# A change to a kernel

A Trainium2 kernel in raw Bass. Each change is traced through the code before it is run; then its result is given, and at the end why.

## The inputs

From the reference program:

~~~python
kernel_name = 'mk_lm_tower_d4_tok_ids512_r4_46eee4'
~~~

The reference program's inputs, by name, type and shape:

~~~text
x: int32 [2, 1024]
L0_tok_feature_table: float32 [121, 37]
L0_tok_special_embed: float32 [4, 128]
L0_tok_W1: float32 [37, 64]
L0_tok_b1: float32 [64]
L0_tok_W2: float32 [64, 128]
L0_tok_b2: float32 [128]
L0_attn_Wq: float32 [128, 128]
L0_attn_bq: float32 [128]
L0_attn_Wk: float32 [128, 128]
L0_attn_bk: float32 [128]
L0_attn_Wv: float32 [128, 128]
L0_attn_bv: float32 [128]
L0_ffn_fc1_w: float32 [512, 128]
L0_ffn_fc1_b: float32 [512]
L0_ffn_fc2_w: float32 [64, 512]
L0_ffn_fc2_b: float32 [64]
L1_attn_w_attn: float32 [128, 1544]
L1_attn_w_proj: float32 [512, 128]
L1_ffn_ln_g: float32 [128]
L1_ffn_ln_b: float32 [128]
L1_ffn_w_r: float32 [8, 128]
L1_ffn_b_r: float32 [8]
L1_ffn_W1: float32 [8, 128, 512]
L1_ffn_b1: float32 [8, 512]
L1_ffn_W2: float32 [8, 512, 128]
L1_ffn_b2: float32 [8, 128]
L2_attn_w_qkv: float32 [384, 128]
L2_attn_w_proj: float32 [128, 128]
L2_attn_b_proj: float32 [128]
L2_ffn_pos_w: float32 [128, 1, 3]
L2_ffn_pos_b: float32 [128]
L2_ffn_qkv_w: float32 [384, 128]
L2_ffn_qkv_b: float32 [384]
L2_ffn_wo_w: float32 [128, 128]
L2_ffn_wo_b: float32 [128]
L3_attn_Lambda_re: float32 [64]
L3_attn_Lambda_im: float32 [64]
L3_attn_B: float32 [64, 128, 2]
L3_attn_C: float32 [128, 64, 2]
L3_attn_D: float32 [128]
L3_attn_log_step: float32 [64]
L3_ffn_gate_w: float32 [128, 16]
L3_ffn_gate_b: float32 [16]
L3_ffn_shared_w1: float32 [128, 192]
L3_ffn_shared_b1: float32 [192]
L3_ffn_shared_w2: float32 [96, 128]
L3_ffn_shared_b2: float32 [128]
L3_ffn_shared_act: float32 [5]
L3_ffn_expert_w1: float32 [16, 128, 192]
L3_ffn_expert_b1: float32 [16, 192]
L3_ffn_expert_w2: float32 [16, 96, 128]
L3_ffn_expert_b2: float32 [16, 128]
L3_ffn_expert_act: float32 [16, 5]
~~~

## The kernel

This version passes the check below. Parts that the changes do not touch are left out, as marked.

~~~python
from contextlib import ExitStack
import numpy as np
import concourse.bass as bass
from concourse import mybir
F32 = mybir.dt.float32
I32 = mybir.dt.int32
ACT = mybir.ActivationFunctionType
ALU = mybir.AluOpType
AX = mybir.AxisListType
P = 128
D = 128
B = 2
S = 1024
# ... lines 14 to 19 left out
BANK = 512
# ... lines 21 to 76 left out
def layernorm(nc, m, name, src, dst, dstT, gain=None, shift=None, loaded=None, fetch=None, pad=None):
    with ExitStack() as ctx:
# ... lines 79 to 121 left out
        def _(pe):
            spin(pe, m, ps[:, 3, :], 8)
            for t in range(TILES):
                pe.wait_ge(normed, t + 1)
                ins = pe.transpose(ps[:, t // 4, (t % 4) * P:(t % 4 + 1) * P], dst[:, t, :], m.ident)
                if t % 4 == 3:
                    ins.then_inc(turned, 1)
                    if t < TILES - 4:
                        spin(pe, m, ps[:, 3, :], 1)
# ... lines 131 to 141 left out
def stage_l0_tables(nc, m, w):
    with ExitStack() as ctx:
# ... lines 144 to 161 left out
        ps_a, ps_e, ps_q, ps_k, ps_v, ps_s, ps_f, ps_t = (
# ... lines 163 to 218 left out
        def _(pe):
# ... lines 220 to 248 left out
            for b in range(B):
                pe.matmul(ps_s[0:VOC, b * VOC:(b + 1) * VOC], qT[:, :], kT[:, :], start=True, stop=False)
                ins = pe.matmul(ps_s[0:VOC, b * VOC:(b + 1) * VOC], m.one[0:VOC, 0:VOC], diag[:, b, :], start=False, stop=True)
# ... lines 252 to 267 left out
            pe.matmul(ps_s[:, :], m.interp, m.fc1T[:, :, :].rearrange("p c d -> p (c d)"), start=True, stop=True).then_inc(w1f_ready, 1)
# ... lines 269 to 281 left out
        def _(act):
# ... lines 283 to 313 left out
            for b in range(B):
                act.activation(prob[:, b, :], ps_s[0:VOC, b * VOC:(b + 1) * VOC], ACT.Exp, bias=nmx[:, b:b + 1],
# ... lines 316 to 321 left out
            act.activation(m.w1f[:, :], ps_s[:, :], ACT.Copy)
# ... lines 323 to 356 left out
        def _(dve):
# ... lines 358 to 410 left out
            dve.tensor_reduce(mx[:, :], ps_s[0:VOC, 0:B * VOC].rearrange("p (b v) -> p b v", b=B), AX.X, ALU.max).then_inc(max_step, 1)
# ... lines 412 to 438 left out
def stage_l0_ffn(nc, m, w):
    NP = N // 2
    with ExitStack() as ctx:
# ... lines 442 to 449 left out
        ps_s = ctx.enter_context(nc.psum_tensor("l0f_ps_s", [P, 2, BANK], F32))
        ps_h = ctx.enter_context(nc.psum_tensor("l0f_ps_h", [P, 2, BANK], F32))
        ps_c = ctx.enter_context(nc.psum_tensor("l0f_ps_c", [P, 2, BANK], F32))
        ps_o = ctx.enter_context(nc.psum_tensor("l0f_ps_o", [P, 2, BANK], F32))
# ... lines 454 to 462 left out
        turn_banks = [ps_h[:, 0, :], ps_h[:, 1, :], ps_s[:, 0, :], ps_s[:, 1, :]]
        block = ctx.enter_context(nc.Block())
        @block.tensor
        def _(pe):
# ... lines 467 to 474 left out
            for b in range(B):
                pe.matmul(ps_s[:, b, :], m.table_x[:, b, :], m.pairhot[:, b * BANK:(b + 1) * BANK], start=True,
# ... lines 477 to 485 left out
            pe.transpose(ps_s[:, 0, 0:ST], ssm.bbar[:, 0, :], m.ident[0:ST, 0:ST])
            pe.transpose(ps_s[:, 0, ST:P], ssm.bbar[:, 1, :], m.ident[0:ST, 0:ST]).then_inc(bbar_turned, 1)
# ... lines 488 to 498 left out
            for t in range(TILES):
# ... lines 500 to 503 left out
                out = ps_o[:, g % 2, (t % 4) * P:(t % 4 + 1) * P]
# ... lines 505 to 518 left out
        def _(act):
            for b in range(B):
                act.wait_ge(pairs_summed, b + 1)
                act.activation(sT[:, b * BANK:(b + 1) * BANK], ps_s[:, b, :], ACT.Copy).then_inc(pairs_copied, 1)
# ... lines 523 to 528 left out
            act.activation(ssm.w1[:, :], ps_s[:, 0, 0:P], ACT.Copy)
            act.activation(ssm.w2[:, 0:ST], ps_s[:, 0, ST:2 * ST], ACT.Copy)
            act.activation(ssm.w2[:, ST:P], ps_s[:, 0, 0:ST], ACT.Copy, scale=-1.0).then_inc(bbar_in, 1)
# ... lines 532 to 541 left out
        def _(dve):
# ... lines 543 to 608 left out
            for g in range(GROUPS):
                dve.wait_ge(out_ready, g + 1)
                dve.tensor_copy(m.h[:, 4 * g:4 * g + 4, :], ps_o[:, g % 2, :].rearrange("p (t d) -> p t d", t=4)).then_inc(out_done, 1)
# ... lines 612 to 713 left out
TH, TW = 8, 16
# ... lines 715 to 747 left out
def topk_attend(nc, m, r):
    SC = float(D) ** -0.5
    PAIR, FIRST, AHEAD = 2 * TH, 8, 4
    KEPT = 4
    nc.disable_value_cache = True
    with ExitStack() as ctx:
# ... lines 754 to 765 left out
        rden = sb("rden", [P, TH])
        accT, o, oT, out = sb("accT", [P, 2 * P]), sb("o", [P, D]), sb("oT", [P, D]), sb("out", [P, D])
        prime = sb("prime", [P, 1])
        ps_s = ctx.enter_context(nc.psum_tensor("ta_ps_s", [P, 2, S], F32))
        ps_t = ctx.enter_context(nc.psum_tensor("ta_ps_t", [P, S], F32))
        ps_o = ctx.enter_context(nc.psum_tensor("ta_ps_o", [P, BANK], F32))
        ps_p = ctx.enter_context(nc.psum_tensor("ta_ps_p", [P, BANK], F32))
        proj_ready, proj_done, q_in, v_in = sem("proj_ready"), sem("proj_done"), sem("q_in"), sem("v_in")
        late_ready, late_done, late_v_ready, late_v_done = sem("late_ready"), sem("late_done"), sem("late_v_ready"), sem("late_v_done")
        max_done = [sem("first_max"), sem("second_max")]
        s_ready, s_free, first_out, left_ready, left_exp, kept, turned, exT_in = (
            sem(x) for x in ("s_ready", "s_free", "first_out", "left_ready", "left_exp", "kept", "turned", "exT_in"))
        acc_out, acc_turned, accT_in, shifted, rden_ready = (
            sem(x) for x in ("acc_out", "acc_turned", "accT_in", "shifted", "rden_ready"))
        values_done, o_ready, o_turned, oT_in, out_ready, out_in, out_used = (
            sem(x) for x in ("values_done", "o_ready", "o_turned", "oT_in", "out_ready", "out_in", "out_used"))
        b_ready, b_in, conv_step, q_first, v_ready, v_done = (
            sem(x) for x in ("b_ready", "b_in", "conv_step", "q_first", "v_ready", "v_done"))
        block = ctx.enter_context(nc.Block())
        PAIRS = TILES // 2
        def place(eng, pair):
            at = Core()
            at.pair, at.item0, at.tile0 = pair, pair * PAIR, pair * 2
            at.key0 = [(pair + k) // (PAIRS // B) * S for k in range(2)]
            if not isinstance(pair, int):
                at.item0, at.tile0 = eng.snap(at.item0), eng.snap(at.tile0)
                if eng is nc.tensor:
                    at.key0 = [eng.snap(x) for x in at.key0]
            return at
        def steps(eng, step):
            for i in range(FIRST):
                step(place(eng, 0), i, False)
            with eng.Fori(0, PAIRS - 1) as pair:
                at = place(eng, pair)
                for i in range(FIRST, PAIR + FIRST):
                    step(at, i, False)
            for i in range(FIRST, PAIR + FIRST):
                step(place(eng, PAIRS - 1), i, True)
        def projected(seq, k):
            kind, grp, half = [(0, 0, 0), (1, 0, 0), (1, 0, 1), (0, 1, 0), (1, 1, 0), (1, 1, 1), (0, 0, 1), (0, 1, 1)][k]
            tokens = slice(seq * S + half * BANK, seq * S + (half + 1) * BANK)
            return kind, grp, tokens
        start_banks = [ps_t[:, 0:BANK], ps_t[:, BANK:2 * BANK], ps_o[:, :], ps_p[:, :]]
        @block.tensor
        def _(pe):
            def project(seq, k, bank):
                kind, grp, tokens = projected(seq, k)
                return pe.matmul(bank, r.wpad[:, kind, grp, :], r.xc[:, tokens], start=True, stop=True)
            def logits(at, i, begin=False):
                h, odd, n = i % TH, (i // TH) % 2, at.item0 + i
                grp = h // 4
                if begin:
                    pe.wait_ge(q_first, 1)
                elif h == 0:
                    pe.wait_ge(q_in, at.tile0 + (i // TH + 1))
                pe.wait_ge(s_free, n + 1)
                for half in range(2):
                    ins = pe.matmul(ps_s[:, i % 2, half * BANK:(half + 1) * BANK], qz[:, odd, h, :],
                                    kT[:, grp, bass.ds(at.key0[i // PAIR] + half * BANK, BANK)], start=True, stop=True)
                ins.then_inc(s_ready, 1)
            def step(at, i, last):
                h, n = i % TH, at.item0 + i
                if i < FIRST:
                    if i >= 1:
                        pe.wait_ge(late_done, i)
                    project(1, i, ps_p[:, :]).then_inc(late_ready, 1)
                if i >= TH and h == 2:
                    tile = at.tile0 + (i // TH - 1)
                    pe.wait_ge(acc_out, tile + 2)
                    pe.wait_ge(out_used, tile + 1)
                    for grp in range(2):
                        ins = pe.transpose(ps_p[:, grp * P:(grp + 1) * P], acc[:, grp, :], m.ident)
                    ins.then_inc(acc_turned, 1)
                if i >= TH and h == 5:
                    tile = at.tile0 + (i // TH - 1)
                    pe.wait_ge(o_ready, tile + 1)
                    pe.transpose(ps_p[:, 0:P], o[:, :], m.ident).then_inc(o_turned, 1)
                if i >= TH and h == 6:
                    tile = at.tile0 + (i // TH - 1)
                    pe.wait_ge(oT_in, tile + 1)
# ... lines 846 to 851 stand in the diff
                    for j in range(CH):
                        ins = pe.transpose(ps_t[:, j * P:(j + 1) * P], ex[:, i % 4, j * P:(j + 1) * P], m.ident)
                    ins.then_inc(turned, 1)
                if i < FIRST and i % 2 == 0:
                    if i >= 2:
                        pe.wait_ge(late_v_done, i // 2)
                    for k in range(2):
                        t, out = slice(S + (i + k) * P, S + (i + k + 1) * P), ps_o[:, (2 + k) * P:(3 + k) * P]
                        ins = pe.matmul(out, r.xc[:, t], m.wqkv3[:, 2, :], start=True, stop=True)
                    ins.then_inc(late_v_ready, 1)
                if i + AHEAD < PAIR or not last:
                    logits(at, i + AHEAD)
                if i < PAIR or not last:
                    if i % PAIR == 0:
                        pe.wait_ge(v_in, at.pair + (i // PAIR + 2))
                    if h % 4 == 3:
                        pe.wait_ge(exT_in, n + 1)
                        if h == 3:
                            pe.wait_ge(acc_out, at.tile0 + (i // TH + 1))
                        grp = h // 4
                        for j in range(CH):
                            for q in range(4):
                                ins = pe.matmul(ps_o[32 * q:32 * q + 2 * TW, grp * P:(grp + 1) * P], vseq[:, j, 4 * grp + q, :],
                                                exT[(i - 3 + q) % 8][:, j, :], start=(j == 0), stop=(j == CH - 1))
                    if h == TH - 1:
                        ins.then_inc(values_done, 1)
                if i == FIRST - 1:
                    pe.wait_ge(late_done, FIRST)
            def project_first(k):
                project(0, k, start_banks[k % 4]).then_inc(proj_ready, 1)
            for n in range(4):
                pe.matmul(ps_p[:, n:n + 1], r.brow[0:1, n // 2, n % 2, :], m.one[0:1, 0:1], start=True, stop=True)
            pe.matmul(ps_p[0:1, P:2 * P], r.bv[:, :], m.wo[:, :], start=True, stop=True).then_inc(b_ready, 1)
            spin(pe, m, ps_s[:, 0, 0:BANK], 4)
            pe.wait_ge(conv_step, 3)
            for k in range(3):
                project_first(k)
            pe.wait_ge(b_in, 2)
            project_first(3)
            pe.wait_ge(proj_done, 3)
            for i in range(2):
                logits(place(pe, 0), i, True)
            for k in range(4, 8):
                pe.wait_ge(proj_done, k - 3)
                project_first(k)
            pe.wait_ge(proj_done, 6)
            for t in range(CH):
                ins = pe.matmul(ps_t[:, t * P:(t + 1) * P], r.xc[:, t * P:(t + 1) * P], m.wqkv3[:, 2, :], start=True, stop=True)
            ins.then_inc(v_ready, 1)
            for i in range(2, AHEAD):
                logits(place(pe, 0), i, True)
            pe.wait_ge(q_in, 1)
            pe.wait_ge(v_done, 1)
            pe.wait_ge(proj_done, 8)
            pe.wait_ge(conv_step, 6)
            steps(pe, step)
        @block.scalar
        def _(act):
            def fetch_values(tile):
                act.activation(vseq[:, :, :, 0:TW + 1], r.v[:, bass.ds(tile, CH), :, :], ACT.Copy).then_inc(v_in, 1)
            def copy_projection(seq, k, bank):
                kind, grp, tokens = projected(seq, k)
                return act.activation((qT, kT)[kind][:, grp, tokens], bank, ACT.Identity, bias=r.bpad[:, kind, grp:grp + 1])
            def all_exp(at, i):
                act.wait_ge(shifted, at.item0 + (i + 1))
                act.wait_ge(first_out, at.item0 + (i + 1))
                act.nop(nofuse=True)
                act.activation(ex[:, i % 4, :], ps_s[:, i % 2, :], ACT.Exp, bias=ntop[:, i % 4:i % 4 + 1], scale=SC).then_inc(s_free, 1)
            def shift(at, i):
                act.wait_ge(max_done[0], at.item0 + (i + 1))
                act.activation(ntop[:, i % 4:i % 4 + 1], top[:, i % 2, 0, 0:1], ACT.Copy, scale=-SC).then_inc(shifted, 1)
            def turn(at, i):
                act.wait_ge(turned, at.item0 + (i + 1))
                act.activation(exT[i % 8].rearrange("p j q -> p (j q)"), ps_t[:, :], ACT.Copy).then_inc(exT_in, 1)
            def step(at, i, last):
                h, n = i % TH, at.item0 + i
                if i + 1 < PAIR or not last:
                    all_exp(at, i + 1)
                if i < PAIR or not last:
                    act.wait_ge(left_ready, n + 1)
                    act.activation(left[:, i % 4, :], left[:, i % 4, :], ACT.Exp, bias=ntop[:, i % 4:i % 4 + 1], scale=SC).then_inc(left_exp, 1)
                if i >= TH and h == 1:
                    act.wait_ge(values_done, at.tile0 + i // TH)
                    act.activation(acc[:, :, :].rearrange("p g q -> p (g q)"), ps_o[:, 0:2 * P], ACT.Copy).then_inc(acc_out, 1)
                if i >= TH and h == 2:
                    act.wait_ge(acc_turned, at.tile0 + i // TH)
                    act.activation(accT[:, :], ps_p[:, 0:2 * P], ACT.Copy).then_inc(accT_in, 1)
                if i >= TH and h == 5:
                    act.wait_ge(o_turned, at.tile0 + i // TH)
                    act.activation(oT[:, :], ps_p[:, 0:P], ACT.Copy).then_inc(oT_in, 1)
                if i >= TH and h == 6:
                    act.wait_ge(out_ready, at.tile0 + i // TH)
                    act.activation(out[:, :], ps_p[:, 0:P], ACT.Copy).then_inc(out_in, 1)
                if 1 <= i <= PAIR or (i > PAIR and not last):
                    turn(at, i - 1)
                if i + 2 < PAIR or not last:
                    shift(at, i + 2)
                if i < FIRST:
                    act.wait_ge(late_ready, i + 1)
                    copy_projection(1, i, ps_p[:, :]).then_inc(late_done, 1)
                if i < FIRST and i % 2 == 1:
                    act.wait_ge(late_v_ready, i // 2 + 1)
                    act.activation(r.v[:, CH + i - 1:CH + i + 1, :, 0:TW],
                                   ps_o[:, 2 * P:4 * P].rearrange("p (t h d) -> p t h d", t=2, h=TH), ACT.Copy).then_inc(late_v_done, 1)
                if i == FIRST - 1:
                    act.wait_ge(late_v_done, FIRST // 2)
                if i == PAIR and not last:
                    act.wait_ge(values_done, at.tile0 + 2)
# ... lines 960 to 962 left out
            act.sem_inc(s_free, 2)
# ... lines 964 to 983 left out
        def _(pool):
# ... lines 985 to 990 left out
            def step(at, i, last):
                if i < PAIR or not last:
# ... lines 993 to 995 left out
                if i >= TH and h == 3:
                    tile = at.tile0 + (i // TH - 1)
# ... lines 998 to 1001 left out
                if i >= TH and h == 7:
                    tile = at.tile0 + (i // TH - 1)
                    pool.wait_ge(out_in, tile + 1)
# ... lines 1005 to 1008 left out
                if i == FIRST - 1:
                    pool.wait_ge(late_done, FIRST)
# ... lines 1011 to 1020 left out
        def _(dve):
            def first_max(at, i):
                dve.wait_ge(s_ready, at.item0 + (i + 1))
                dve.nop(nofuse=True)
                dve.max(top[:, i % 2, 0, :], ps_s[:, i % 2, :]).then_inc(max_done[0], 1)
            def first_replace(at, i):
# ... lines 1027 to 1029 left out
                dve.match_replace(left[:, i % 4, :], top[:, i % 2, 0, :], ps_s[:, i % 2, :], -BIG).then_inc(first_out, 1)
# ... lines 1031 to 1038 left out
            def step(at, i, last):
                more, here = i + 1 < PAIR or not last, i < PAIR or not last
# ... lines 1041 to 1048 left out
                if i >= TH and i % TH == 3:
                    tile = at.tile0 + (i // TH - 1)
                    dve.wait_ge(accT_in, tile + 1)
                    dve.reciprocal(rden[:, :], accT[:, :].rearrange("p (h d) -> p h d", h=TH)[:, :, TW]).then_inc(rden_ready, 1)
            for b in range(B):
# ... lines 1054 to 1061 left out
                if b == 0:
                    dve.wait_ge(b_ready, 1)
                    dve.tensor_copy(r.bpad[:, :, :].rearrange("p a b -> p (a b)"), ps_p[:, 0:4]).then_inc(b_in, 1)
                    dve.tensor_tensor(r.wo_b[:, :], r.wo_b[:, :], ps_p[0:1, P:2 * P], ALU.add).then_inc(b_in, 1)
# ... lines 1066 to 1079 left out
def ssm_run(nc, m, r):
    JOBS = N // BANK
    with ExitStack() as ctx:
# ... lines 1083 to 1089 left out
        ps_o = ctx.enter_context(nc.psum_tensor("l3r_ps_o", [P, 2, BANK], F32))
# ... lines 1091 to 1094 left out
        def _(pe):
# ... lines 1096 to 1101 left out
            for j in range(JOBS):
# ... lines 1103 to 1108 left out
                for t in range(4):
                    c = slice(t * P, (t + 1) * P)
                    pe.matmul(ps_o[:, j % 2, c], u[:, j % 2, c], r.v1[:, :], start=True, stop=False)
                    pe.matmul(ps_o[:, j % 2, c], v[:, j % 2, c], r.v2[:, :], start=False, stop=False)
                    ins = pe.matmul(ps_o[:, j % 2, c], m.xnT[:, j * BANK + t * P:j * BANK + (t + 1) * P], r.dd[:, :], start=False, stop=True)
                ins.then_inc(out_ready, 1)
        @block.vector
        def _(dve):
            def add(j):
                dve.wait_ge(out_ready, j + 1)
                hh = m.h[:, 4 * j:4 * j + 4, :]
                dve.tensor_tensor(hh, hh, ps_o[:, j % 2, :].rearrange("p (t d) -> p t d", t=4), ALU.add).then_inc(out_used, 1)
# ... lines 1121 to 1214 left out
def l3_experts(nc, m, r, w):
# ... lines 1216 to 1220 left out
    with ExitStack() as ctx:
# ... lines 1222 to 1330 left out
        def _(pe):
# ... lines 1332 to 1391 left out
            for t in range(TILES):
                ins = pe.transpose(banks[t // 4][:, (t % 4) * P:(t % 4 + 1) * P], r.gates[:, t, :], m.ident)
                if t % 4 == 3:
                    ins.then_inc(gates_turned, 1)
                    spin(pe, m, ps_h[:, 3, :], 1)
# ... lines 1397 to 1510 left out
def slots(nc, m, r, name, E, blocks, scale=None, warm=0):
    with ExitStack() as ctx:
# ... lines 1513 to 1522 left out
        ps_t = ctx.enter_context(nc.psum_tensor(f"{name}_ps_t", [P, BANK], F32))
# ... lines 1524 to 1528 left out
        def _(pe):
# ... lines 1530 to 1532 left out
            spin(pe, m, ps_w, warm)
# ... lines 1534 to 1615 left out
def l1_norm(nc, m, r):
    with ExitStack() as ctx:
# ... lines 1618 to 1666 left out
        def _(pe):
            spin(pe, m, ps[:, 3, :], 8)
            for t in range(TILES):
                pe.wait_ge(normed, t + 1)
                ins = pe.transpose(ps[:, t // 4, (t % 4) * P:(t % 4 + 1) * P], r.hn[:, t, :], m.ident)
                if t % 4 == 3:
                    ins.then_inc(turned, 1)
                    if t < TILES - 4:
                        spin(pe, m, ps[:, 3, :], 1)
# ... lines 1676 to 1681 left out
def l1_experts_l2_attn(nc, m, r, w):
# ... lines 1683 to 1687 left out
    with ExitStack() as ctx:
# ... lines 1689 to 1691 left out
        at = [8 * 512 + N]
# ... lines 1693 to 1709 left out
        at[0] = 0
# ... lines 1711 to 1835 left out
        def _(pe):
# ... lines 1837 to 1917 left out
            spin(pe, m, ps[:, 4, :], 20)
# ... lines 1919 to 1933 left out
            spin(pe, m, ps[:, 7, :], 24)
            sums(0)
            spin(pe, m, ps[:, 7, :], 10)
# ... lines 1937 to 1943 left out
            spin(pe, m, ps[:, 7, :], 6)
            sums(3)
            outputs(1)
            spin(pe, m, ps[:, 7, :], 4)
# ... lines 1948 to 2154 left out
def spin(pe, m, bank, n):
    for _ in range(n):
        pe.matmul(bank[:, 0:256], m.ident, m.consts[:, 0:256], start=True, stop=True)
# ... lines 2158 to 2609 left out
    at, part = 0, {}
# ... lines 2611 to 2615 left out
    m.quarter, m.order, m.before, m.firsts = part["quarter"], part["order"], part["before"], part["firsts"]
# ... lines 2617 to 2685 left out
~~~

## The check

Each version is built for the chip and then run in the instruction-level simulator with its race detector on. The run must end, and the outputs must be finite and agree with the reference within bounds. A version can fail by a data race, a semaphore race, a deadlock, NaN or inf, wrong values, a read of memory that it has not written, or a refusal by the build. The simulator fills memory that was never written with NaN and refuses most reads of bytes that still belong to an earlier tile.

## Change 1, to the kernel above

~~~diff
--- before.py
+++ after.py
@@ -846,6 +846,11 @@
                     pe.matmul(ps_p[:, 0:P], oT[:, :], m.wo[:, :], start=True, stop=False)
                     pe.matmul(ps_p[:, 0:P], m.one[0:1, :], r.wo_b[:, :], start=False, stop=True).then_inc(out_ready, 1)
                 if i < PAIR or not last:
+                    if i >= FIRST and h in (2, 4, 5, 6):
+                        spin(pe, m, ps_o[:, 2 * P:4 * P], 2)
+                    if i in (2 * TH, 2 * TH + 1):
+                        pe.wait_ge(out_in, at.tile0 + 1)
+                        spin(pe, m, ps_p[:, 0:2 * P], 2)
                     if i >= 1:
                         pe.wait_ge(exT_in, at.item0 + i)
                     pe.wait_ge(kept, n + (KEPT + 1))
~~~

### Trace

1. The diff has one hunk, in the tensor-engine `step`, inside `if i < PAIR or not last`, before `pe.wait_ge(exT_in, at.item0 + i)`.
   - Added: for `i >= 8` and h in (2, 4, 5, 6), two spins into `ps_o[:, 256:512]`.
   - Added: for i in (16, 17), a wait `out_in >= tile0 + 1` and two spins into `ps_p[:, 0:256]`.
   - No allocation changes and nothing is removed.

2. Operands. `spin` issues `pe.matmul(bank[:, 0:256], m.ident, m.consts[:, 0:256], start=True, stop=True)`. Both slices passed are 256 columns wide, since 2P:4P is 256:512 and 0:2P is 0:256. Each output is 1 KiB within one 2 KiB bank. The same two SBUF inputs already feed `spin(pe, m, ps_s[:, 0, 0:BANK], 4)` in this stage's prologue. The operands are legal and written.

3. Who reads `ps_o`? The scalar engine reads it at `late_v_ready` (columns 256:512, i = 1, 3, 5, 7) and at h == 1 (columns 0:256). The second read shares the bank with the spins, so disjoint columns do not help: the Trainium skill's PSUM page makes a collision a matter of bank and quadrant.

4. First trip, pair 0, i = 10, h = 2. Could the accumulator copy still be running? Earlier in the same step the tensor engine executes `pe.wait_ge(acc_out, tile + 2)` with tile = 0, so the value is 2. The values block at i = 3 waits `acc_out >= 1` before any copy, so one initial count is implied. Value 2 is therefore the copy of scalar step 9. The spin at i = 10 follows that read.

5. Is the fourth late value copy ordered as well? Printed tensor waits reach only `late_v_done >= 3` at i = 6. The fourth copy belongs to scalar step 7, ahead of the step 9 copy on the same strict FIFO queue, and that later copy raises `acc_out`. The wait of 2 covers it.

6. Spins at i = 12, 13, 14. The next scalar read of 0:256 waits for `values_done`, which the final matmul of h == 7 (i = 15) raises. Matmuls complete in program order, so all these spins finish before that increment, and the copy happens at scalar step 17.

7. Spins at i = 18, 20, 21, 22. At i = 18, tile = 1 and the wait is `acc_out >= 3`, which is the step 17 copy. The following read waits for the values of i = 23. A middle trip, pair 1: tile0 = 2, and i = 10 waits for 4, being one initial count plus copies of tiles 0, 1 and 2. The last, pair 7, stops at i < 16, so only 10, 12, 13, 14 spin, with `acc_out >= 16` at i = 10.

8. Does `start=True` break an accumulation? Group 0 runs all its j inside h == 3, and group 1 inside h == 7. Both end with `stop=(j == CH - 1)` before their step ends. Spins at h = 4, 5, 6 clear bits over the whole bank while no group is open; data in columns 0:256 stays. Group 1 begins with its own start. The spin at h = 2 comes before group 0. No partial sum is lost.

9. `ps_p` at i = 16 and 17. Its last tensor write was the output matmul pair at i = 14, closed by `stop=True`, and the last reader is the scalar copy into `out` with `.then_inc(out_in, 1)`. For pair 0 that copy makes `out_in` 1, the value awaited; step 22 makes it 2. Pair 1 awaits 3, met by its own step 14. The earlier h == 2 and h == 5 reads precede it in scalar order. Late projections ended at i = 7 under `late_done >= FIRST`, and the vector reads of `ps_p` precede `b_in >= 2`.

10. Does a later reader see spin garbage? The next read of `ps_p` is scalar step 18, after `acc_turned`, raised by transposes at i = 18 that overwrite both 128-column halves. The spun values are replaced first.

11. Can the new wait stall a cycle? At i = 16 the tensor engine waits for scalar step 14. The next existing line waits for `exT_in >= item0 + 16`, raised by `turn(at, 15)` in scalar step 16, which already lies after step 14. So `out_in` asks for nothing further along, and its copy needs only `out_ready` from tensor step 14. In the last trip i = 16 is excluded by the guard. Only the scalar copy is printed incrementing `out_in`, and the pool already waits for `tile + 1`, so the counts agree.

12. Weighing: the riskiest new access is the spin at i = 10 in the bank the scalar engine copies from. `pe.wait_ge(acc_out, tile + 2)` in the same step closes it, and `out_in` closes the `ps_p` case. No fault is found on the printed lines; the forecast is a pass.

Verdict before the run: it passes the check (chance of passing: 94 in 100).

### Result

The version passed the check. It also gave the right result on a Trainium2 chip.

## Why change 1 passed

A near version failed with a data race:

~~~text
PsumBankConflict: PSUM bank conflict (core 0): PE WRITE(ta_ps_s) and the earlier DVE READ(ta_ps_s) both use PSUM bank 0, partitions 0-31, and nothing orders them: the earlier instruction is DVE instruction #883 and engine PE is only synchronized with DVE instructions through #879.
Prior Instruction I-11852 : DVE MatchReplace out=[dt.float32@ta_left_set+2048:[[4096, 128], [1, 1024]]] in=[dt.float32@ta_top_set:[[32, 128], [1, 8]], dt.float32@ta_ps_s_set:[[2048, 128], [1, 1024]]] imm_value=-1e+30  update:S[ta_first_out]++1
[cut]
~~~

From that version to this one:

~~~diff
--- before.py
+++ after.py
@@ -847,7 +847,9 @@
                     pe.matmul(ps_p[:, 0:P], m.one[0:1, :], r.wo_b[:, :], start=False, stop=True).then_inc(out_ready, 1)
                 if i < PAIR or not last:
-                    if i % 4 != 3 and i + AHEAD < PAIR + FIRST:
-                        pe.wait_ge(s_free, n + 1)
-                        spin(pe, m, ps_s[:, i % 2, 0:BANK], 2)
+                    if i >= FIRST and h in (2, 4, 5, 6):
+                        spin(pe, m, ps_o[:, 2 * P:4 * P], 2)
+                    if i in (2 * TH, 2 * TH + 1):
+                        pe.wait_ge(out_in, at.tile0 + 1)
+                        spin(pe, m, ps_p[:, 0:2 * P], 2)
                     if i >= 1:
                         pe.wait_ge(exT_in, at.item0 + i)
~~~

The change is safe because each spin goes into a bank whose reads are already awaited. The easiest place to break was `spin(pe, m, ps_o[:, 2 * P:4 * P], 2)`. The scalar engine copies columns 0:256 of that bank. By the Trainium skill's PSUM page a collision goes by bank and quadrant, so other columns would not help. At i = 10 the earlier `pe.wait_ge(acc_out, tile + 2)` asks for 2: one initial count plus the copy of scalar step 9. The next copy awaits `values_done`, raised by a matmul behind the spins, and matmuls complete in order. No `ps_o` group is open at h = 2, 4, 5 or 6. For `ps_p`, `pe.wait_ge(out_in, at.tile0 + 1)` covers the last copy, and the transposes of i = 18 overwrite the spun columns before they are read.

The near version spun into `ps_s[:, i % 2, 0:BANK]` behind `pe.wait_ge(s_free, n + 1)`. With `act.sem_inc(s_free, 2)`, that count is met by the exp of item n - 2. But `AHEAD` is 4, so the slot already held the logits of item n + 2, which MatchReplace reads. The message says exactly this kind of thing: PE writes `ta_ps_s` bank 0, synchronized only through #879 while #883 reads. The items involved are likely these; the message does not name them.

The trace in hindsight. The forecast was right. Steps 4, 6 and 9 decided it: the `acc_out` wait, the `values_done` increment behind the spins, and the `out_in` wait. Step 11 is false in "its copy needs only `out_ready` from tensor step 14": the in-order scalar queue must first pass `all_exp(at, 15)`, with its `shifted` and `first_out` waits, and `left_ready` for item 14. These do not need tensor step 16's spins, so no cycle arises. The initial count of `acc_out` in step 4 was inferred; its increment is not printed. Steps 3 and 9 omit the prologue's projection copies out of `ps_o` and `ps_p`; `pe.wait_ge(proj_done, 8)` stands before `steps`. The pass settles the doubt over that count and the absence of a cycle.

To carry over. When filler matmuls are added to a PSUM bank, find which item the bank holds at that moment and whether the waits already executed cover every reader of the whole bank. A count that freed the slot for an earlier item, as `s_free >= n + 1` did, does not cover logits issued ahead.
